# A change to a kernel

A Trainium2 kernel in Tile. Each change is traced through the code before it is run; then its result is given, and at the end why.

## The inputs

From the reference program:

~~~python
kernel_name = 'mk_flamingo_gated_d1_seqx_r2_0bf9e9'
~~~

The reference program's inputs, by name, type and shape:

~~~text
x: float32 [16, 256, 1024]
ctx_512: float32 [16, 256, 256]
g_xattn: float32 [1]
g_ffn: float32 [1]
L0_ffn_w_cls: float32 [64, 1024]
L0_ffn_bias: float32 [64]
L0_ffn_w_gate_up: float32 [32, 1024, 1024]
L0_ffn_w_down: float32 [32, 512, 1024]
~~~

## The kernel

This version passes the check below.

~~~python
import math
from contextlib import ExitStack
import concourse.bacc as bacc
import concourse.bass as bass
import concourse.tile as tile
from concourse import bass_utils, mybir
from concourse._compat import with_exitstack
F16 = mybir.dt.float16
F32 = mybir.dt.float32
I32 = mybir.dt.int32
AF = mybir.ActivationFunctionType
ALU = mybir.AluOpType
AX = mybir.AxisListType
PSUM = bass.MemoryType.PSUM
DRAM = bass.MemoryType.DRAM
P = 128
B, S, H = 16, 256, 1024
CT = 256
QH, KV, D, G = 32, 8, 32, 4
T = B * S
NT = T // P
E, Z, TOPK = 32, 32, 8
NE = E + Z
I = 512
CAP = 512
NB = CAP // P
HC = H // P
IC = I // P
ROW = H + E
WS = 64.0
SIZES = (128, 160, 192, 256, 320, 384, 448, 512)
EPS = 1e-5
TUNE = dict(man=0, fp=0, hint=1, pc=((0, 3, 3, 2), (2, 2, 2, 2), (1, 3, 3, 1)), c0=2, post=4, hi=(), lo=(), r=(0, 0), q=(1, 1),
            lx=-16, lc=-16, lk=-12, ls=(-14, -13, -12, -11), ln=(-10, -6), lh=(-8, -2), ll=(-7, -1),
            mn=(8, 0), mt=(10, 0), mp=(10, 4), F=16, sv=3, sw=4,
            rs=(35, 36, 37, 39), rn=(40, 47), rh=(43, 49), rl=(44, 50), rg=(54, 54), rnv=(), lnv=(), lhv=(), rhv=(), dup=0,
            rt=(55, 55, 56, 56, 57, 57, 57, 58), zw=-3, zz=-2,
            cl=(8, 9, 40), cv=(70,) * 12, st=30)
@with_exitstack
def block_kernel(ctx, tc, x, ctxv, g_xattn, g_ffn, w_cls, bias, w_gu, w_dn, out, nb=B, moe=True, ne=E):
    nc = tc.nc
    xf = x.rearrange("b s h -> (b s) h")
    cp = ctx.enter_context(tc.tile_pool(name="cp", bufs=1))
    dp = ctx.enter_context(tc.tile_pool(name="dp", bufs=1, space=DRAM))
    sp = ctx.enter_context(tc.tile_pool(name="shared", bufs=1))
    stg = [sp.tile([P, 4096], F32, name=f"stg{i}") for i in range(3)]
    wg = [sp.tile([P, 8192], F16, name=f"wg{i}") for i in range(3)]
    wd = [sp.tile([P, 8192], F16, name=f"wd{i}") for i in range(2)]
    xb = [sp.tile([P, 8192], F16, name=f"xb{i}") for i in range(2)]
    xg = dp.tile([T + P, ROW], F32, name="xg")
    cum = dp.tile([E * NT, P], F32, name="cum")
    tg = cp.tile([P, 2], F32, name="tg")
    gscale = cp.tile([P, 1], F32, name="gscale")
    incl = cp.tile([P, NT + 1, E], F32, name="incl")
    sloti = cp.tile([P, NB], I32, name="sloti")
    slot = cp.tile([P, NB], F32, name="slot")
    erowi = cp.tile([P, E], I32, name="erowi")
    erow = cp.tile([P, E], F32, name="erow")
    actx = ExitStack()
    if TUNE["man"]:
        actx.enter_context(tc.manual_schedule())
    atp = actx.enter_context(tc.tile_pool(name="atp", bufs=1))
    p2 = actx.enter_context(tc.tile_pool(name="p2", bufs=2))
    p3 = actx.enter_context(tc.tile_pool(name="p3", bufs=3))
    ps_s = actx.enter_context(tc.tile_pool(name="ps_s", bufs=2, space=PSUM))
    ps_t = actx.enter_context(tc.tile_pool(name="ps_t", bufs=2, space=PSUM))
    ps_o = actx.enter_context(tc.tile_pool(name="ps_o", bufs=1, space=PSUM))
    ps_m = actx.enter_context(tc.tile_pool(name="ps_m", bufs=1, space=PSUM))
    ones_h = atp.tile([P, P], F16, name="ones_h")
    tri = atp.tile([P, P], F16, name="tri")
    ident = atp.tile([P, P], F16, name="ident")
    bias_b = atp.tile([P, NE], F32, name="bias_b")
    bcol = atp.tile([E, B + 1], F32, name="bcol")
    wch = atp.tile([P, HC, NE], F16, name="wch")
    wcl = atp.tile([P, HC, NE], F16, name="wcl")
    mhalf = atp.tile([P, 2], F32, name="mhalf")
    qsrcs = [stg[0].bitcast(F16)[:, i * 4096 : i * 4096 + 4096].rearrange("p (h c) -> p h c", h=QH) for i in range(2)]
    ksrcs = [stg[1].bitcast(F16)[:, i * 2048 : i * 2048 + 2048].rearrange("p (j k c) -> p j k c", j=2, k=KV)
             for i in range(2)]
    cts = [stg[1][:, 2048 + i * 512 : 2560 + i * 512].rearrange("p (j k d) -> p j k d", j=2, k=KV) for i in range(2)]
    xn1 = stg[1][:, 3072:]
    pfs = [stg[2][:, i * 1024 : i * 1024 + 1024].rearrange("p (g s) -> p g s", g=G) for i in range(4)]
    qTs = [w.rearrange("p (h s) -> p h s", h=QH) for w in wg]
    quarters = [w[:, i * 2048 : i * 2048 + 2048] for w in wd for i in range(4)]
    phs = [quarters[i].rearrange("p (k g s) -> p k g s", k=2, g=G) for i in (0, 2, 4)]
    pls = [quarters[i].rearrange("p (k g s) -> p k g s", k=2, g=G) for i in (1, 3, 5)]
    kT2 = atp.tile([P, KV, S], F16, name="kT2")
    kTs = [quarters[6].rearrange("p (k s) -> p k s", k=KV), quarters[7].rearrange("p (k s) -> p k s", k=KV), kT2]
    xts = [w.bitcast(F32)[:, i * 2048 : i * 2048 + 2048].rearrange("p (j h) -> p j h", j=2) for w in xb for i in range(2)]
    vs = [atp.tile([P, 2, KV, 2, D + 1], F16, name=f"vv{i}") for i in range(3)]
    ISQ = 1.0 / math.sqrt(D)
    LAST = nb - 1
    state = {}
    events = []
    def at(when, fn, sub=5):
        events.append((when, sub, len(events), fn))
    def constants():
        nc.gpsimd.memset(mhalf, -0.5)
        for i in range(2):
            nc.gpsimd.memset(ksrcs[i][:, :, :, 96:128], 0.0)
            nc.gpsimd.memset(ksrcs[i][:, :, :, 96:97], 1.0)
        for i in range(2):
            nc.gpsimd.memset(qsrcs[i][:, :, 64:128], 0.0)
        nc.gpsimd.memset(ones_h, 1.0)
        nc.gpsimd.affine_select(tri, ones_h, pattern=[[1, P]], compare_op=ALU.is_ge,
                                fill=0.0, base=0, channel_multiplier=-1)
        nc.gpsimd.affine_select(ident, tri, pattern=[[-1, P]], compare_op=ALU.is_ge,
                                fill=0.0, base=0, channel_multiplier=1)
        for vv in vs:
            nc.gpsimd.memset(vv[:, :, :, 0, D : D + 1], 1.0)
            nc.gpsimd.memset(vv[:, :, :, 1, D : D + 1], 0.0)
        nc.gpsimd.iota(sloti, pattern=[[P, NB]], base=0, channel_multiplier=1)
        nc.gpsimd.iota(erowi, pattern=[[NT, E]], base=0, channel_multiplier=0)
    def gates():
        nc.sync.dma_start(tg[:, 0:1], g_xattn.rearrange("(o n) -> o n", o=1).to_broadcast([P, 1]))
        nc.sync.dma_start(tg[:, 1:2], g_ffn.rearrange("(o n) -> o n", o=1).to_broadcast([P, 1]))
        nc.sync.dma_start(bias_b, bias.rearrange("(o n) -> o n", o=1).to_broadcast([P, NE]))
        nc.scalar.activation(tg, tg, AF.Tanh)
    def router_weights():
        wc = stg[2][:NE, :H]
        h16, l16 = [stg[2][:NE, H + 512 * i : H + 512 * i + 512].bitcast(F16) for i in range(2)]
        nc.sync.dma_start(wc, w_cls)
        nc.scalar.mul(h16, wc, WS)
        nc.vector.scalar_tensor_tensor(l16, wc, WS, h16, op0=ALU.mult, op1=ALU.subtract)
        nc.sync.dma_start_transpose(wch, h16)
        nc.sync.dma_start_transpose(wcl, l16)
    def zeros():
        zt = wg[2].bitcast(F32)[:, :ROW]
        nc.gpsimd.memset(zt, 0.0)
        nc.sync.dma_start(xg[T:, :], zt)
        nc.sync.dma_start(out[T:, :], zt[:, :H])
        nc.vector.memset(incl[:, 0], 0.0)
        nc.vector.memset(bcol[:, 0:1], 0.0)
        nc.vector.tensor_scalar_mul(gscale, tg[:, 1:2], 1.5 / WS)
        nc.vector.tensor_copy(slot, sloti)
        nc.vector.tensor_copy(erow, erowi)
    def split_lo(eng, lo, full, hi):
        eng.tensor_sub(lo, full, hi)
    def norm(eng, xn, x, r, nm):
        if eng is nc.scalar:
            eng.activation(xn, x, AF.Identity, bias=nm, scale=r)
        else:
            eng.tensor_scalar(xn, x, r, nm, op0=ALU.mult, op1=ALU.add)
    def layernorm(s, xt, when, t0, tagp):
        def stats(j):
            if j == 0:
                s[tagp + "st"] = p2.tile([P, 2, 2, 6], F32, tag=tagp + "st", name="st")
            for c in range(2):
                nc.vector.bn_stats(s[tagp + "st"][:, j, c, :], xt[:, j, c * 512 : c * 512 + 512])
        def power():
            mv = s[tagp + "mv"] = p2.tile([P, 2, 2], F32, tag=tagp + "mv", name="mv")
            for j in range(2):
                nc.vector.bn_aggr(mv[:, j, :], s[tagp + "st"][:, j])
            v = s[tagp + "v"] = p2.tile([P, 2], F32, tag=tagp + "v", name="v")
            nc.vector.tensor_scalar_add(v, mv[:, :, 1], EPS)
            y = s[tagp + "r"] = p2.tile([P, 2], F32, tag=tagp + "y", name="y")
            nc.gpsimd.tensor_tensor(y, v, mhalf, op=ALU.pow)
        def newton():
            v, y = s[tagp + "v"], s[tagp + "r"]
            t = p2.tile([P, 2], F32, tag=tagp + "t", name="t")
            nc.vector.scalar_tensor_tensor(t, y, -0.5, y, op0=ALU.mult, op1=ALU.mult)
            nc.vector.tensor_mul(t, t, v)
            nc.vector.scalar_tensor_tensor(y, t, 1.5, y, op0=ALU.add, op1=ALU.mult)
            nm = s[tagp + "nm"] = p2.tile([P, 2], F32, tag=tagp + "m", name="nm")
            nc.vector.scalar_tensor_tensor(nm, s[tagp + "mv"][:, :, 0], -1.0, y, op0=ALU.mult, op1=ALU.mult)
        at(when + t0[0], lambda: stats(0))
        at(when + t0[1], lambda: stats(1))
        at(when + t0[2], power)
        at(when + t0[3], newton)
    def stage_load(b):
        xt, ct, ks = xts[b % 4], cts[b % 2], ksrcs[b % 2]
        vv, kT, qT = vs[b % 3], kTs[b % 3], qTs[b % 3]
        s = state[b] = dict(xt=xt, vv=vv, kT=kT, qT=qT)
        fast = b == 0
        def fetch_x():
            for j in range(2):
                nc.sync.dma_start(xt[:, j], x[b, j * P : j * P + P])
        def fetch_c():
            nc.sync.dma_start(ct.rearrange("p j k d -> p j (k d)"), ctxv[b].rearrange("(j p) c -> p j c", p=P))
        def keys():
            nc.scalar.copy(vv[:, :, :, 0, :D], ct)
            nc.vector.tensor_sub(vv[:, :, :, 1, :D], ct, vv[:, :, :, 0, :D])
            nc.vector.tensor_copy(ks[:, :, :, 0:32], vv[:, :, :, 0, :D])
            nc.vector.tensor_copy(ks[:, :, :, 32:64], vv[:, :, :, 0, :D])
            nc.vector.tensor_copy(ks[:, :, :, 64:96], vv[:, :, :, 1, :D])
            for j in range(2):
                nc.sync.dma_start_transpose(kT[:, :, j * P : j * P + P], ks[:, j].rearrange("p k c -> p (k c)"))
        def scaled(j):
            eng = nc.vector if fast and j or j in TUNE["lnv"] else nc.scalar
            norm(eng, xn1, xt[:, j], s["ar"][:, j : j + 1], s["anm"][:, j : j + 1])
        def high(j):
            xn = xn1.rearrange("p (h d) -> p h d", h=QH)
            if fast and j or j in TUNE["lhv"]:
                nc.vector.tensor_copy(qsrcs[j][:, :, 0:32], xn)
            else:
                nc.scalar.copy(qsrcs[j][:, :, 0:32], xn)
        def low(j):
            xn = xn1.rearrange("p (h d) -> p h d", h=QH)
            qs = qsrcs[j]
            split_lo(nc.vector if fast else [nc.vector, nc.gpsimd][TUNE["q"][j]], qs[:, :, 32:64], xn, qs[:, :, 0:32])
            if not TUNE["dup"]:
                nc.vector.tensor_copy(qs[:, :, 64:96], qs[:, :, 0:32])
            for c in range(4):
                nc.sync.dma_start_transpose(qT[:, c * 8 : c * 8 + 8, j * P : j * P + P],
                                            qs[:, c * 8 : c * 8 + 8, :].rearrange("p h c -> p (h c)"))
            if TUNE["dup"]:
                nc.sync.dma_start(qT[64:96, :, j * P : j * P + P], qT[0:32, :, j * P : j * P + P])
        L = 16 * b
        at(L + TUNE["lx"], fetch_x)
        at(L + TUNE["lc"], fetch_c)
        layernorm(s, xt, L, TUNE["ls"], "a")
        at(L + TUNE["lk"], keys)
        for j in range(2):
            at(L + TUNE["ln"][j], lambda j=j: scaled(j))
            at(L + TUNE["lh"][j], lambda j=j: high(j))
            at(L + TUNE["ll"][j], lambda j=j: low(j))
    def stage_max(b):
        s = state[b]
        qT, kT = s["qT"], s["kT"]
        def maxima(q, j, h2):
            if h2 == 0 and j == 0:
                s["rm"] = p2.tile([P, 2, 16], F32, tag="rm", name="rm")
            sc = ps_s.tile([P, 2, S], F32, tag="sc", name="sc")
            for u in range(2):
                h = 16 * q + 2 * h2 + u
                nc.tensor.matmul(sc[:, u, :], qT[:96, h, j * P : j * P + P], kT[:96, h // G, :],
                                 start=True, stop=True)
            nc.vector.reduce_max(s["rm"][:, j, 2 * h2 : 2 * h2 + 2], sc, axis=AX.X)
        def negate(q):
            rmh = p2.tile([P, 2, 16], F16, tag="rmh", name="rmh")
            nc.vector.tensor_scalar_mul(rmh, s["rm"], -1.0)
            s["rmh"] = rmh
        def turn(q):
            rmT = s["rmT"] = ps_m.tile([16, 2, P], F16, tag="m", name="rmT")
            for j in range(2):
                nc.tensor.transpose(rmT[:, j, :], s["rmh"][:, j, :], ident)
        def place(q):
            rmS = p2.tile([16, 2, P], F16, tag="rmS", name="rmS")
            nc.vector.tensor_copy(rmS, s["rmT"])
            nc.sync.dma_start(qT[96:97, 16 * q : 16 * q + 16, :], rmS.rearrange("h j s -> h (j s)"))
        M = 16 * b
        for q in range(2):
            for j in range(2):
                for h2 in range(8):
                    n = 16 * q + 8 * j + h2
                    at(M + n // 2, lambda q=q, j=j, h2=h2: maxima(q, j, h2), 1 + 2 * (n % 2))
            at(M + 8 * q + TUNE["mn"][0], lambda q=q: negate(q), TUNE["mn"][1])
            at(M + 8 * q + TUNE["mt"][0], lambda q=q: turn(q), TUNE["mt"][1])
            at(M + 8 * q + TUNE["mp"][0], lambda q=q: place(q), TUNE["mp"][1])
    def stage_soft(b):
        s = state[b]
        qT, kT, vv, xt = s["qT"], s["kT"], s["vv"], s["xt"]
        def scores(i):
            c, k = i // 2, i % 2
            st = s["st", i] = ps_t.tile([P, G, S], F32, tag="st", name="st")
            for u in range(2):
                nc.tensor.matmul(st[:, 2 * u : 2 * u + 2, :], kT[:97, c, k * P : k * P + P],
                                 qT[:97, c * G + 2 * u : c * G + 2 * u + 2, :], start=True, stop=True)
        def probs(i):
            c, k = i // 2, i % 2
            n = KV * b + c
            pf, ph, pl, st = pfs[(2 * n + k) % 4], phs[n % 3], pls[n % 3], s.pop(("st", i))
            nc.scalar.activation(pf, st, AF.Exp, scale=ISQ)
            if i in TUNE["hi"]:
                nc.vector.tensor_copy(ph[:, k], pf)
            else:
                nc.scalar.activation(ph[:, k], st, AF.Exp, scale=ISQ)
            split_lo(nc.vector if i in TUNE["lo"] else nc.gpsimd, pl[:, k], pf, ph[:, k])
        def values(c):
            n3 = (KV * b + c) % 3
            ph, pl = phs[n3], pls[n3]
            o = s["o"] = ps_o.tile([P, 2, G, D + 1], F32, tag="o", name="o")
            for j in range(2):
                for g in range(G):
                    n = 0
                    for a, w in ((ph, 0), (ph, 1), (pl, 0)):
                        for k in range(2):
                            nc.tensor.matmul(o[:, j, g, :], a[:, k, g, j * P : j * P + P], vv[:, k, c, w, :],
                                             start=n == 0, stop=n == 5)
                            n += 1
        def weigh(c):
            o = s["o"]
            rc = p3.tile([P, 2, G], F32, tag="rc", name="rc")
            nc.vector.reciprocal(rc, o[:, :, :, D])
            t1 = s["t1"] = p2.tile([P, 2, G, D], F32, tag="t1", name="t1")
            nc.vector.tensor_mul(t1, o[:, :, :, :D], rc.unsqueeze(3).to_broadcast([P, 2, G, D]))
        def add(c):
            cs = slice(c * P, c * P + P)
            nc.vector.scalar_tensor_tensor(xt[:, :, cs], s["t1"].rearrange("p j g d -> p j (g d)"), tg[:, 0:1],
                                           xt[:, :, cs], op0=ALU.mult, op1=ALU.add)
        def store():
            nc.sync.dma_start(out[b * S : b * S + S, :].rearrange("(j p) h -> p j h", p=P), xt)
        F = 16 * b + TUNE["F"]
        for i in range(16):
            at(F + i - 1, lambda i=i: scores(i), 2)
            at(F + i, lambda i=i: probs(i), 2)
        for c in range(KV):
            at(F + 2 * c + TUNE["sv"], lambda c=c: values(c), 4)
            at(F + 2 * c + TUNE["sw"], lambda c=c: weigh(c), 2)
            at(F + 2 * c + TUNE["sw"], lambda c=c: add(c), 4)
        at(F + 14 + TUNE["sw"] + (1 if b < LAST else TUNE["st"]), store)
    def stage_route(b):
        s = state[b]
        x1 = s["xt"]
        last = b == LAST
        s["rw"], s["hT"], s["xn"] = [None] * 2, [None] * 2, [None] * 2
        def scaled(j):
            s["xn"][j] = p3.tile([P, H], F32, tag="xh", name="xn2")
            eng = nc.vector if last and j or j in TUNE["rnv"] else nc.scalar
            norm(eng, s["xn"][j], x1[:, j], s["br"][:, j : j + 1], s["bnm"][:, j : j + 1])
        def high(j):
            rw = s["rw"][j] = p2.tile([P, H], F32, tag="row", name="row")
            if j in TUNE["rhv"]:
                nc.vector.tensor_copy(rw.bitcast(F16)[:, :H], s["xn"][j])
            else:
                nc.scalar.copy(rw.bitcast(F16)[:, :H], s["xn"][j])
        def low(j):
            row = s["rw"][j].bitcast(F16)
            split_lo(nc.vector if last else [nc.vector, nc.gpsimd][TUNE["r"][j]], row[:, H : 2 * H], s["xn"][j], row[:, :H])
            hT = s["hT"][j] = p3.tile([P, 2 * HC, P], F16, tag="xh", name="hT")
            for u in range(2):
                nc.sync.dma_start_transpose(hT[:, u * HC : u * HC + HC, :], row[:, u * H : u * H + H])
            t = 2 * b + j
            nc.sync.dma_start(xg[t * P : t * P + P, :H], s["rw"][j])
        def logits(j):
            if j == 0:
                s["lg"] = ps_m.tile([P, 2, NE], F32, tag="m", name="lg")
            n = 0
            for c in range(HC):
                for u, w in ((0, wch), (0, wcl), (1, wch)):
                    nc.tensor.matmul(s["lg"][:, j], s["hT"][j][:, u * HC + c], w[:, c, :],
                                     start=n == 0, stop=n == 3 * HC - 1)
                    n += 1
        def softmax():
            lg = s["lg"]
            mx = p2.tile([P, 2], F32, tag="mx", name="mx")
            nc.vector.reduce_max(mx, lg, axis=AX.X)
            nc.vector.tensor_scalar_mul(mx, mx, -1.0 / WS)
            s["mx"] = mx
        def exps():
            lg, mx = s["lg"], s["mx"]
            sc = s["sc"] = p2.tile([P, 2, NE], F32, tag="scr", name="scr", bufs=1)
            se = s["se"] = p2.tile([P, 2], F32, tag="se", name="se")
            for j in range(2):
                nc.scalar.activation(sc[:, j], lg[:, j], AF.Exp, bias=mx[:, j : j + 1], scale=1.0 / WS,
                                     accum_out=se[:, j : j + 1])
        def scored():
            sc, se = s["sc"], s["se"]
            nc.vector.reciprocal(se, se)
            nc.vector.tensor_mul(sc, sc, se.unsqueeze(2).to_broadcast([P, 2, NE]))
            zz = s["zz"] = p2.tile([P, 2, NE], F32, tag="zz", name="zz", bufs=1)
            nc.vector.tensor_add(zz, sc, bias_b.unsqueeze(1).to_broadcast([P, 2, NE]))
        def topk():
            zz = s["zz"]
            m8 = p2.tile([P, 2, 8], F32, tag="m8", name="m8")
            zr = p2.tile([P, 2, NE], F32, tag="zr", name="zr", bufs=1)
            for j in range(2):
                nc.vector.max(m8[:, j], zz[:, j])
            for j in range(2):
                nc.vector.match_replace(zr[:, j], m8[:, j], zz[:, j], -3e38)
            mk = s["mk"] = p2.tile([P, 2, NE], F16, tag="mk", name="mk", bufs=1)
            nc.vector.tensor_tensor(mk, zr, zz, op=ALU.not_equal)
        def counts():
            mk = s["mk"]
            cT = ps_m.tile([E, 2, P], F32, tag="m", name="cT")
            nc.tensor.matmul(cT[:, 0], mk[:, 0, :E], tri, start=True, stop=True)
            nc.tensor.matmul(cT[:, 1], mk[:, 0, :E], ones_h, start=True, stop=False)
            nc.tensor.matmul(cT[:, 1], mk[:, 1, :E], tri, start=False, stop=True)
            cS = p2.tile([E, 2, P], F32, tag="cS", name="cS", bufs=1)
            nc.vector.tensor_scalar_add(cS, cT, bcol[:, b : b + 1])
            nc.vector.tensor_copy(bcol[:, b + 1 : b + 2], cS[:, 1, P - 1 : P])
            nc.sync.dma_start(cum.rearrange("(e j) p -> e j p", j=NT)[:, 2 * b : 2 * b + 2, :], cS)
        def totals():
            mk = s["mk"]
            tt = ps_m.tile([P, 2, E], F32, tag="m", name="tt")
            nc.tensor.matmul(tt[:, 0], ones_h, mk[:, 0, :E], start=True, stop=True)
            for j in range(2):
                nc.tensor.matmul(tt[:, 1], ones_h, mk[:, j, :E], start=j == 0, stop=j == 1)
            nc.vector.tensor_add(incl[:, 2 * b + 1 : 2 * b + 3, :], tt,
                                 incl[:, 2 * b : 2 * b + 1, :].to_broadcast([P, 2, E]))
        def chosen():
            sc = s["sc"]
            nc.vector.tensor_mul(sc, sc, s["mk"])
            sm = s["sm"] = p2.tile([P, 2, 2], F32, tag="sm", name="sm")
            nc.vector.reduce_sum(sm, sc.rearrange("p j (a e) -> p j a e", a=2), axis=AX.X)
            f = s["f"] = p2.tile([P, 2], F32, tag="f", name="f")
            nc.vector.scalar_tensor_tensor(f, sm[:, :, 0], 1e-20, sm[:, :, 1], op0=ALU.add, op1=ALU.add)
            nc.vector.reciprocal(f, f)
        def weights():
            sm, f = s["sm"], s["f"]
            g = p2.tile([P, 2], F32, tag="gz", name="g")
            nc.vector.scalar_tensor_tensor(g, sm[:, :, 1], 1.5, f, op0=ALU.mult, op1=ALU.mult)
            nc.vector.tensor_scalar_mul(f, f, gscale)
            nc.vector.scalar_tensor_tensor(f, g, 1.0, f, op0=ALU.add, op1=ALU.mult)
            wt = p2.tile([P, 2, E], F32, tag="wt", name="wt")
            nc.vector.tensor_mul(wt, s["sc"][:, :, :E], f.unsqueeze(2).to_broadcast([P, 2, E]))
            nc.sync.dma_start(xg[b * S : b * S + S, H:].rearrange("(j p) e -> p j e", p=P), wt)
        R = 16 * b
        layernorm(s, x1, R, TUNE["rs"], "b")
        for j in range(2):
            at(R + TUNE["rn"][j], lambda j=j: scaled(j))
            at(R + TUNE["rh"][j], lambda j=j: high(j))
            at(R + TUNE["rl"][j], lambda j=j: low(j))
            at(R + TUNE["rg"][j], lambda j=j: logits(j))
        for fn, when in zip((softmax, exps, scored, topk, counts, totals, chosen, weights), TUNE["rt"]):
            at(R + when, fn)
    ex = {}
    def load(e, q):
        if q < 2:
            t = stg[q].rearrange("p (c a f) -> p c a f", c=HC, a=2)
            for a in range(2):
                nc.sync.dma_start(t[:, :, a, :], w_gu[e].rearrange("(c p) f -> p c f", p=P)[
                    :, :, a * I + q * 256 : a * I + q * 256 + 256])
        else:
            nc.sync.dma_start(stg[2].rearrange("p (c h) -> p c h", c=IC),
                              w_dn[e].rearrange("(c p) h -> p c h", p=P))
    def convert(e):
        for q in range(3):
            w = wd[e % 2] if q == 2 else wg[(1 + 2 * e + q) % 3]
            ex.setdefault(e, {}).setdefault("w", []).append(w)
            for k in range(4):
                src = stg[q][:, k * 1024 : k * 1024 + 1024]
                h = w[:, k * 1024 : k * 1024 + 1024]
                l = w[:, 4096 + k * 1024 : 5120 + k * 1024]
                nc.scalar.mul(h, src, WS)
                nc.vector.scalar_tensor_tensor(l, src, WS, h, op0=ALU.mult, op1=ALU.subtract)
                if k == 3 and 0 < e < ne - 1:
                    load(e + 1, q)
                yield
    at(-100, constants)
    at(-100, gates, 6)
    at(TUNE["zw"], router_weights)
    at(TUNE["zz"], zeros)
    for b in range(nb):
        stage_load(b)
        stage_max(b)
        stage_soft(b)
        stage_route(b)
    side = convert(0)
    if moe:
        for q in range(3):
            at(16 * nb + TUNE["cl"][q], lambda q=q: load(0, q))
        for when in TUNE["cv"]:
            at(16 * nb + when, lambda: next(side))
    for _, _, _, fn in sorted(events, key=lambda v: v[:3]):
        fn()
    actx.close()
    if not moe:
        return
    mp = ctx.enter_context(tc.tile_pool(name="mpool", bufs=1))
    tp = ctx.enter_context(tc.tile_pool(name="tpool", bufs=2))
    rp = ctx.enter_context(tc.tile_pool(name="rpool", bufs=3))
    ap = ctx.enter_context(tc.tile_pool(name="apool", bufs=1))
    ps_g = ctx.enter_context(tc.tile_pool(name="ps_g", bufs=2, space=PSUM))
    ps_y = ctx.enter_context(tc.tile_pool(name="ps_y", bufs=1, space=PSUM))
    ctx.enter_context(tc.manual_schedule())
    jt = mp.tile([P, NB, E], F32, name="jt")
    ridx = mp.tile([P, NB, E], I32, name="ridx")
    cmp1 = mp.tile([P, NB, NT], F16, name="cmp1")
    def locate(e0, e1):
        es = slice(e0, e1)
        n = e1 - e0
        if n == 1:
            nc.vector.tensor_tensor(cmp1, incl[:, 1:, e0].unsqueeze(1).to_broadcast([P, NB, NT]),
                                    slot.unsqueeze(2).to_broadcast([P, NB, NT]), op=ALU.is_le)
            nc.vector.reduce_sum(jt[:, :, e0], cmp1, axis=AX.X)
        else:
            for bk in range(NB):
                cmp = tp.tile([P, NT, n], F16, tag="cg", name="cmp")
                nc.vector.tensor_scalar(cmp, incl[:, 1:, es], slot[:, bk : bk + 1], None, op0=ALU.is_le)
                nc.vector.reduce_sum(jt[:, bk, es], cmp.rearrange("p j e -> p e j"), axis=AX.X)
        nc.vector.tensor_scalar_min(jt[:, :, es], jt[:, :, es], float(NT - 1))
        nc.vector.tensor_add(ridx[:, :, es], jt[:, :, es], erow[:, es].unsqueeze(1).to_broadcast([P, NB, n]))
    nbf = mp.tile([1, 2, E], F32, name="nbf")
    nbi = mp.tile([1, 2, E], I32, name="nbi")
    def sizes():
        for i, steps in enumerate((range(P, CAP, P), SIZES[:-1])):
            k = len(steps)
            lim = tp.tile([1, k], F32, tag="tk", name="lim")
            for n, v in enumerate(steps):
                nc.gpsimd.memset(lim[:, n : n + 1], float(v))
            gt = tp.tile([1, E, k], F32, tag="cg", name="gt")
            nc.vector.tensor_tensor(gt, incl[0:1, NT].unsqueeze(2).to_broadcast([1, E, k]),
                                    lim.unsqueeze(1).to_broadcast([1, E, k]), op=ALU.is_gt)
            nc.vector.reduce_sum(nbf[:, i], gt, axis=AX.X)
        nc.vector.tensor_copy(nbi, nbf)
    ET = mybir.EngineType
    ENGINES = (ET.PE, ET.Activation, ET.DVE, ET.Pool, ET.SP)
    FETCHERS = (ET.Pool, ET.SP)
    def reg(e, i, engines, n):
        return nc.values_load(nbi[0:1, i, e : e + 1], engines=engines, min_val=0, max_val=n - 1)
    def index(v, engines):
        return {k: v for k in engines}
    def seek(e):
        cg = tp.tile([P, NB, P], F32, tag="cg", name="cg")
        for bk in range(NB):
            nc.gpsimd.indirect_dma_start(
                out=cg[:, bk], out_offset=None, in_=cum,
                in_offset=bass.IndirectOffsetOnAxis(ap=ridx[:, bk, e : e + 1], axis=0),
                bounds_check=E * NT - 1, oob_is_err=False)
        ex.setdefault(e, {})["cg"] = cg
    def find(e):
        cg = ex[e]["cg"]
        nc.vector.tensor_tensor(cg, cg, slot.unsqueeze(2).to_broadcast([P, NB, P]), op=ALU.is_le)
        tk = tp.tile([P, NB], F32, tag="tk", name="tk")
        nc.vector.reduce_sum(tk, cg, axis=AX.X)
        nc.vector.scalar_tensor_tensor(tk, jt[:, :, e], float(P), tk, op0=ALU.mult, op1=ALU.add)
        pd = tp.tile([P, NB], F32, tag="pd", name="pd")
        nc.vector.tensor_scalar(pd, tk, float(T), slot[:, 0:1], op0=ALU.is_ge, op1=ALU.mult)
        ti = tp.tile([P, NB], I32, tag="ti", name="ti", bufs=4)
        nc.vector.tensor_add(ti, tk, pd)
        ex[e]["ti"] = ti
    def fetch(e):
        s = ex[e]
        xT = xb[e % 2].rearrange("p (c t) -> p c t", c=2 * HC)
        sw = tp.tile([P, NB], F32, tag="sw", name="sw", bufs=3)
        s.update(xT=xT, sw=sw)
        for arm in tc.Switch(index(reg(e, 0, FETCHERS, NB), FETCHERS), NB):
            gs = []
            def weight(bk):
                nc.gpsimd.tensor_copy(sw[:, bk : bk + 1], gs[bk][:, H + e : H + e + 1])
            for bk in range(arm + 1):
                if bk == 3:
                    weight(0)
                g = rp.tile([P, ROW], F32, tag="g", name="g")
                nc.gpsimd.indirect_dma_start(
                    out=g, out_offset=None, in_=xg,
                    in_offset=bass.IndirectOffsetOnAxis(ap=s["ti"][:, bk : bk + 1], axis=0),
                    bounds_check=T + P - 1, oob_is_err=False)
                gh = g.bitcast(F16)
                for u in range(2):
                    nc.sync.dma_start_transpose(xT[:, u * HC : u * HC + HC, bk * P : bk * P + P],
                                                gh[:, u * H : u * H + H])
                gs.append(g)
            for bk in range(1 if arm == 3 else 0, arm + 1):
                weight(bk)
    def down(e, bk, M, y, cs=range(IC)):
        s = ex[e]
        dh = s["w"][2][:, :4096].rearrange("p (c h) -> p c h", c=IC)
        dl = s["w"][2][:, 4096:].rearrange("p (c h) -> p c h", c=IC)
        bs = slice(bk * P, bk * P + M)
        for c in cs:
            for i, (a, w) in enumerate(((ah, dh), (ah, dl), (al, dh))):
                for hf in range(2):
                    nc.tensor.matmul(y[:M, hf], a[:, c, bs], w[:, c, hf * 512 : hf * 512 + 512],
                                     start=c == 0 and i == 0, stop=c == IC - 1 and i == 2)
        if IC - 1 not in cs:
            return
        ys = tp.tile([P, H], F32, tag="ys", name="ys")
        nc.scalar.activation(ys[:M, :512], y[:M, 0], AF.Copy, scale=s["sw"][:M, bk : bk + 1])
        nc.vector.tensor_scalar_mul(ys[:M, 512:], y[:M, 1], s["sw"][:M, bk : bk + 1])
        nc.gpsimd.indirect_dma_start(
            out=out, out_offset=bass.IndirectOffsetOnAxis(ap=s["ti"][:M, bk : bk + 1], axis=0),
            in_=ys[:M], in_offset=None, compute_op=ALU.add)
    yt = [ps_y.tile([P, 2, 512], F32, name=f"y{i}") for i in range(2)]
    ah = ap.tile([P, IC, CAP], F16, name="ah")
    al = ap.tile([P, IC, CAP], F16, name="al")
    def expert(e, N, side):
        s = ex[e]
        xT = s["xT"]
        wh = [w[:, :4096].rearrange("p (c a f) -> p c a f", c=HC, a=2) for w in s["w"][:2]]
        wl = [w[:, 4096:].rearrange("p (c a f) -> p c a f", c=HC, a=2) for w in s["w"][:2]]
        def up(g, j, a, ts):
            fs = slice((j % 2) * P, (j % 2) * P + P)
            m = 0
            for c in range(HC):
                for w, u in ((wh, 0), (wh, 1), (wl, 0)):
                    nc.tensor.matmul(g[:, ts], w[j // 2][:, c, a, fs], xT[:, u * HC + c, ts],
                                     start=m == 0, stop=m == 3 * HC - 1)
                    m += 1
        pieces = TUNE["pc"][min(N // 64 - 1, 3) - 1]
        first = []
        if e == 0:
            first = [[ps_g.tile([P, CAP], F32, tag=f"g{a}", name="g") for a in range(2)] for j in range(2)]
            for t in range(0, N, P):
                for j in range(2):
                    for a in range(2):
                        up(first[j][a], j, a, slice(t, min(t + P, N)))
        for j in range(IC):
            gu = first[j] if j < len(first) else []
            for a in range(len(gu), 2):
                g = ps_g.tile([P, CAP], F32, tag=f"g{a}", name="g")
                up(g, j, a, slice(0, N))
                gu.append(g)
            for _ in range(pieces[j]):
                next(side, None)
            sl = tp.tile([P, CAP], F32, tag="sl", name="sl")
            nc.scalar.activation(sl[:, :N], gu[0][:, :N], AF.Silu, scale=1.0 / WS)
            nc.vector.scalar_tensor_tensor(sl[:, :N], gu[1][:, :N], 1.0 / WS, sl[:, :N], op0=ALU.mult, op1=ALU.mult)
            nc.vector.tensor_copy(ah[:, j, :N], sl[:, :N])
            split_lo(nc.vector, al[:, j, :N], sl[:, :N], ah[:, j, :N])
        n = (N + P - 1) // P
        for bk in range(1, n):
            down(e, bk, min(P, N - bk * P), yt[(n - bk) % 2])
        down(e, 0, P, yt[0], range(TUNE["c0"]))
    locate(0, 1)
    seek(0)
    locate(1, 2)
    find(0)
    sizes()
    fetch(0)
    if ne > 1:
        for q in range(3):
            load(1, q)
    seek(1)
    find(1)
    fetch(1)
    locate(2, E)
    seek(2)
    find(2)
    seek(3)
    ex[0]["na"] = reg(0, 1, ENGINES, len(SIZES))
    for e in range(ne):
        if e + 1 < ne:
            ex[e + 1]["na"] = reg(e + 1, 1, ENGINES, len(SIZES))
        for arm in tc.Switch(index(ex[e]["na"], ENGINES), len(SIZES), hint=f"size{e}" if e and TUNE["hint"] else None):
            if e + 1 < ne:
                ex.setdefault(e + 1, {}).pop("w", None)
            side = convert(e + 1) if e + 1 < ne else iter(())
            expert(e, SIZES[arm], side)
        if e + 2 < ne and TUNE["fp"] == 0:
            fetch(e + 2)
        if e + 1 < ne and TUNE["hint"]:
            tc.switch_hint(index(ex[e + 1]["na"], ENGINES), len(SIZES), f"size{e + 1}")
        for i in range(TUNE["post"]):
            next(side, None)
        if e + 2 < ne and TUNE["fp"] == 1:
            fetch(e + 2)
        down(e, 0, P, yt[0], range(TUNE["c0"], IC))
        for _ in side:
            pass
        if e + 3 < ne:
            find(e + 3)
        if e + 4 < ne:
            seek(e + 4)
        del ex[e]
def kernel(x, ctx_512, g_xattn, g_ffn, L0_ffn_w_cls, L0_ffn_bias, L0_ffn_w_gate_up, L0_ffn_w_down, nb=B, moe=True, ne=E):
    arrays = {
        "x": x, "ctx_512": ctx_512, "g_xattn": g_xattn, "g_ffn": g_ffn, "w_cls": L0_ffn_w_cls,
        "bias": L0_ffn_bias, "w_gate_up": L0_ffn_w_gate_up, "w_down": L0_ffn_w_down,
    }
    nc = bacc.Bacc("TRN2", target_bir_lowering=False, num_devices=1)
    ap = {k: nc.dram_tensor(k, v.shape, F32, kind="ExternalInput").ap() for k, v in arrays.items()}
    out = nc.dram_tensor("out", (T + P, H), F32, kind="ExternalOutput").ap()
    with tile.TileContext(nc) as tc:
        block_kernel(tc, ap["x"], ap["ctx_512"], ap["g_xattn"], ap["g_ffn"], ap["w_cls"], ap["bias"],
                     ap["w_gate_up"], ap["w_down"], out, nb=nb, moe=moe, ne=ne)
    res = bass_utils.run_bass_kernel_spmd(nc, [arrays], core_ids=[0])
    return res.results[0]["out"][:T].reshape(B, S, H)
~~~

## The check

Each version is built for the chip and then run in the instruction-level simulator with its race detector on. The run must end, and the outputs must be finite and agree with the reference within bounds. A version can fail by a data race, a semaphore race, a deadlock, NaN or inf, wrong values, a read of memory that it has not written, or a refusal by the build. The simulator fills memory that was never written with NaN and refuses most reads of bytes that still belong to an earlier tile. Tile gives a tile its slot at its first write; tiles of one tag take their slots in the order in which the code first writes them, while other ready work may be reordered; a deadlock over slots is found when the kernel is built.

## Change 1, to the kernel above

~~~diff
--- before.py
+++ after.py
@@ -35,7 +35,7 @@
             mn=(8, 0), mt=(10, 0), mp=(10, 4), F=16, sv=3, sw=4,
             rs=(35, 36, 37, 39), rn=(40, 47), rh=(43, 49), rl=(44, 50), rg=(54, 54), rnv=(), lnv=(), lhv=(), rhv=(), dup=0,
             rt=(55, 55, 56, 56, 57, 57, 57, 58), zw=-3, zz=-2,
-            cl=(8, 9, 40), cv=(70,) * 12, st=30)
+            cl=(8, 9, 40), cv=(70,) * 12, cm=(71, 71), out0=0, st=30)
 @with_exitstack
 def block_kernel(ctx, tc, x, ctxv, g_xattn, g_ffn, w_cls, bias, w_gu, w_dn, out, nb=B, moe=True, ne=E):
     nc = tc.nc
@@ -442,6 +442,8 @@
             at(16 * nb + TUNE["cl"][q], lambda q=q: load(0, q))
         for when in TUNE["cv"]:
             at(16 * nb + when, lambda: next(side))
+        for q, when in enumerate(TUNE["cm"]):
+            at(16 * nb + when, lambda q=q: load(1, q), 8)
     for _, _, _, fn in sorted(events, key=lambda v: v[:3]):
         fn()
     actx.close()
@@ -499,41 +501,46 @@
                 in_offset=bass.IndirectOffsetOnAxis(ap=ridx[:, bk, e : e + 1], axis=0),
                 bounds_check=E * NT - 1, oob_is_err=False)
         ex.setdefault(e, {})["cg"] = cg
-    def find(e):
-        cg = ex[e]["cg"]
-        nc.vector.tensor_tensor(cg, cg, slot.unsqueeze(2).to_broadcast([P, NB, P]), op=ALU.is_le)
+    def find(e, bs=slice(0, NB)):
+        s = ex[e]
+        cg, n = s["cg"], bs.stop - bs.start
+        if bs.start == 0:
+            s["ti"] = tp.tile([P, NB], I32, tag="ti", name="ti", bufs=4)
+        nc.vector.tensor_tensor(cg[:, bs], cg[:, bs], slot[:, bs].unsqueeze(2).to_broadcast([P, n, P]), op=ALU.is_le)
         tk = tp.tile([P, NB], F32, tag="tk", name="tk")
-        nc.vector.reduce_sum(tk, cg, axis=AX.X)
-        nc.vector.scalar_tensor_tensor(tk, jt[:, :, e], float(P), tk, op0=ALU.mult, op1=ALU.add)
+        nc.vector.reduce_sum(tk[:, bs], cg[:, bs], axis=AX.X)
+        nc.vector.scalar_tensor_tensor(tk[:, bs], jt[:, bs, e], float(P), tk[:, bs], op0=ALU.mult, op1=ALU.add)
         pd = tp.tile([P, NB], F32, tag="pd", name="pd")
-        nc.vector.tensor_scalar(pd, tk, float(T), slot[:, 0:1], op0=ALU.is_ge, op1=ALU.mult)
-        ti = tp.tile([P, NB], I32, tag="ti", name="ti", bufs=4)
-        nc.vector.tensor_add(ti, tk, pd)
-        ex[e]["ti"] = ti
-    def fetch(e):
+        nc.vector.tensor_scalar(pd[:, bs], tk[:, bs], float(T), slot[:, 0:1], op0=ALU.is_ge, op1=ALU.mult)
+        nc.vector.tensor_add(s["ti"][:, bs], tk[:, bs], pd[:, bs])
+    def fetch(e, between=lambda: None):
         s = ex[e]
         xT = xb[e % 2].rearrange("p (c t) -> p c t", c=2 * HC)
         sw = tp.tile([P, NB], F32, tag="sw", name="sw", bufs=3)
         s.update(xT=xT, sw=sw)
+        def rows(bk):
+            g = rp.tile([P, ROW], F32, tag="g", name="g")
+            nc.gpsimd.indirect_dma_start(
+                out=g, out_offset=None, in_=xg,
+                in_offset=bass.IndirectOffsetOnAxis(ap=s["ti"][:, bk : bk + 1], axis=0),
+                bounds_check=T + P - 1, oob_is_err=False)
+            gh = g.bitcast(F16)
+            for u in range(2):
+                nc.sync.dma_start_transpose(xT[:, u * HC : u * HC + HC, bk * P : bk * P + P],
+                                            gh[:, u * H : u * H + H])
+            return g
+        def weight(bk, g):
+            nc.gpsimd.tensor_copy(sw[:, bk : bk + 1], g[:, H + e : H + e + 1])
+        g0 = [rows(0)] if e == 0 or TUNE["out0"] else []
+        between()
         for arm in tc.Switch(index(reg(e, 0, FETCHERS, NB), FETCHERS), NB):
-            gs = []
-            def weight(bk):
-                nc.gpsimd.tensor_copy(sw[:, bk : bk + 1], gs[bk][:, H + e : H + e + 1])
-            for bk in range(arm + 1):
+            gs = list(g0)
+            for bk in range(len(gs), arm + 1):
                 if bk == 3:
-                    weight(0)
-                g = rp.tile([P, ROW], F32, tag="g", name="g")
-                nc.gpsimd.indirect_dma_start(
-                    out=g, out_offset=None, in_=xg,
-                    in_offset=bass.IndirectOffsetOnAxis(ap=s["ti"][:, bk : bk + 1], axis=0),
-                    bounds_check=T + P - 1, oob_is_err=False)
-                gh = g.bitcast(F16)
-                for u in range(2):
-                    nc.sync.dma_start_transpose(xT[:, u * HC : u * HC + HC, bk * P : bk * P + P],
-                                                gh[:, u * H : u * H + H])
-                gs.append(g)
+                    weight(0, gs[0])
+                gs.append(rows(bk))
             for bk in range(1 if arm == 3 else 0, arm + 1):
-                weight(bk)
+                weight(bk, gs[bk])
     def down(e, bk, M, y, cs=range(IC)):
         s = ex[e]
         dh = s["w"][2][:, :4096].rearrange("p (c h) -> p c h", c=IC)
@@ -596,18 +603,17 @@
     locate(0, 1)
     seek(0)
     locate(1, 2)
-    find(0)
     sizes()
-    fetch(0)
+    find(0, slice(0, 1))
+    fetch(0, lambda: find(0, slice(1, NB)))
+    locate(2, E)
     if ne > 1:
-        for q in range(3):
+        for q in range(len(TUNE["cm"]), 3):
             load(1, q)
     seek(1)
     find(1)
     fetch(1)
-    locate(2, E)
     seek(2)
-    find(2)
     seek(3)
     ex[0]["na"] = reg(0, 1, ENGINES, len(SIZES))
     for e in range(ne):
@@ -618,6 +624,8 @@
                 ex.setdefault(e + 1, {}).pop("w", None)
             side = convert(e + 1) if e + 1 < ne else iter(())
             expert(e, SIZES[arm], side)
+        if e == 0:
+            find(2)
         if e + 2 < ne and TUNE["fp"] == 0:
             fetch(e + 2)
         if e + 1 < ne and TUNE["hint"]:
~~~

### Trace

**Step 1. Hunks in order.**
- TUNE gains `cm=(71, 71)` and `out0=0`.
- The event list gains `load(1, 0)` and `load(1, 1)` at 16*nb+71, sub 8. They write `stg[0]` and `stg[1]`.
- `find` takes a slice `bs`. It touches `cg`, `tk`, `pd`, `ti`, `jt` and `slot`.
- `fetch` gains `between`, `rows` and `weight(bk, g)`. For e == 0 the first `g` (pool `rp`, tag "g", 3 slots) is allocated before the Switch.
- Preamble: `sizes()` comes before `find(0)`, which is split in two. `locate(2, E)` moves up, only `load(1, 2)` stays, and `find(2)` leaves.
- Loop: `find(2)` runs after expert 0's Switch.

**Step 2. Early loads.** Could `load(1, q)` overwrite `stg[q]` before expert 0 is converted? `cv=(70,) * 12` gives 12 `next(side)` calls, and `convert(0)` has 3 × 4 yields. All reads of `stg` by `convert(0)` are therefore traced at 70, and the loads at 71. For e = 0, `0 < e < ne - 1` is false, so no load comes from inside `convert(0)`. The WAR on `stg` is a tracked dependency. `convert(1)` later reads `stg[0]`, `stg[1]` from these loads and `stg[2]` from `range(2, 3)`. Every piece of expert 1 is loaded once.

**Step 3. Sliced `find`.** For `slice(0, 1)`, n = 1:
- `cg[:, 0:1]` is [P,1,P] and `slot[:, 0:1]` broadcasts to the same shape.
- The reduce writes `tk[:, 0:1]`; `jt[:, 0:1, 0]` is [P,1].
- `pd[:, 0:1]` is written, then `ti[:, 0:1]`.

For `slice(1, 4)`, n = 3: new `tk` and `pd` tiles are written in columns 1:4 and read only there, so no unwritten column is read. `s["ti"]` is allocated only when `bs.start == 0`, so both parts fill one tile. The gather of `rows(0)` reads column 0, and the second part writes columns 1:4, which are disjoint bytes. Arms with bk ≥ 1 read columns written by `between()`, traced before the Switch. The values match the old `find`.

**Step 4. Tag "cg", 2 slots.** `seek(0)` fills `cg0`, which now stays live across `sizes()`. The first `gt` takes the second slot and is released after its `reduce_sum`. Must the second `gt` wait for `cg0`, whose reader `find(0)` is later on the same Vector queue? With slots drawn from a free pool, the second `gt` takes the slot the first one left. Strict rotation would make it a cycle, but a slot comes from whatever is free, so this closes.

`locate(2, E)` writes four `cmp` tiles in turn after `find(0)` is finished. `cg1` is consumed by `find(1)`. Then `seek(2)` and `seek(3)` hold both slots. Expert 0's Switch uses "sl", "ys" and the PSUM tags, not "cg". `find(2)` then frees `cg2`, `find(3)` at the end of trip 0 frees `cg3`, and `seek(4)` takes a slot. There is no shortage.

**Step 5. Tags "ti", "sw", "tk".** "ti" holds ti0, ti1 and ti2 after `find(2)`, then ti3 at the end of trip 0: four slots, four tiles. "sw" holds sw0, sw1 and sw2 in `fetch(2)`: three slots. "tk" serves two `lim` tiles and then short-lived `tk` tiles. `fetch(2)` runs after `find(2)`, so `ex[2]["ti"]` exists. All fit.

**Step 6. Moved `locate(2, E)`.** It writes `jt[:, :, 2:32]` and `ridx[:, :, 2:32]`, while `seek(1)` reads column 1, written by `locate(1, 2)`. `seek(2)` and `seek(3)` follow the move. The order of writer and reader holds.

**Step 7. Tag "g", 3 slots, expert 0.** `g0 = [rows(0)] if e == 0 or TUNE["out0"] else []` gives tile G0 its slot before the Switch. Each arm then reads it through `weight(0, gs[0])`. The arms run as follows:
- Arm 0: the `rows` loop is empty; `weight(0)`.
- Arm 1: rows(1), so two slots; then weights.
- Arm 2: rows(1) and rows(2), so three slots; then weights.
- Arm 3: rows(1) and rows(2) fill all three slots. At bk = 3 `weight(0, gs[0])` runs, and `rows(3)` first writes a fourth `g`.

In the old code G0 was a tile of arm 3 alone. `weight(0)` was its last accessor, so its release lay inside that arm and freed a slot for the fourth gather. Who frees a slot now? G1 and G2 are read by `weight(1)` and `weight(2)` in the closing loop, after `rows(3)` on the same Pool stream. They cannot free one. Only G0 remains.

G0 has one release, dependent on all its accessors, and these now lie in all four arms. An arm is scheduled as a discrete unit and cannot interleave with instructions outside it. A tile born outside and read in every arm is free on every path only after the Switch has joined. A release within arm 3 would be absent when arms 0 to 2 are taken. `rows(3)` would thus need a slot whose release stands behind the Switch containing `rows(3)`. That is a cycle over slots, found at build, whatever the data choose at run time.

**Step 8. Limit of step 7.** Arm 3 is traced last, and its `weight(0)` precedes `rows(3)`, so every accessor of G0 is already traced by then. A builder that drops the release right after the last traced accessor would let arm 3 proceed. The lines placing a release relative to a Switch are not printed. The Trainium skill does not say. The finding is likely, not certain.

**Step 9. Remaining accesses in `fetch`.** `rows(0)` writes `xT` columns 0:128 of `xb[0]`, and the arms write the others. Two streams of crossbar transposes corrupt each other, as the Trainium skill's DMA page warns; here all are issued from `nc.sync`, one stream. `weight` runs on GpSimd, SBUF to SBUF, which is legal. The count register is loaded after `between()`, from `nbi` written in `sizes()`. For e ≥ 1, `out0=0` leaves `g0` empty, and the arm code equals the old one.

**Step 10. Weighing.** Values, shapes and orderings check out, and no race or unwritten read appears. The one place where a resource falls short is arm 3 of expert 0's `fetch`: four `g` tiles over three slots, with the only candidate for release now owned outside the Switch. The forecast is a slot deadlock found at build. A pass remains quite possible if that release is placed at the last accessor inside arm 3, directly after `weight(0, gs[0])`.

Verdict before the run: it deadlocks (chance of passing: 42 in 100).

### Result

The version deadlocked.

~~~text
DeadlockException: Deadlock detected!
Tile g_13914 (needed by I-13917, InstDMACopy from kernel.py::523) is waiting for a slot of tag 'g' (without tag= or offset=, a tile's tag is its name) of pool 'rpool' (bufs=3); all of that tag's slots are held by g_13852, g_13901, g_13907.
If the tiles on a line above must be live at the same time, raise bufs= for their tag or give some of them another tag.
  line 653, in kernel: with tile.TileContext(nc) as tc:
~~~

## Trying a fix

Step 7 found this: `g_13852` is likely G0, and `g_13901`, `g_13907` arm 3's next two gathers; the waiting DMA is `rows(3)` with `bufs=3`. G0 needs a slot outside tag `g`. Tag `ys`, idle until expert 0, costs 256 bytes per partition.

~~~diff
--- before.py
+++ after.py
@@ -519,6 +519,6 @@
         sw = tp.tile([P, NB], F32, tag="sw", name="sw", bufs=3)
         s.update(xT=xT, sw=sw)
-        def rows(bk):
-            g = rp.tile([P, ROW], F32, tag="g", name="g")
+        def rows(bk, pool=rp, tag="g"):
+            g = pool.tile([P, ROW], F32, tag=tag, name="g")
             nc.gpsimd.indirect_dma_start(
                 out=g, out_offset=None, in_=xg,
@@ -532,5 +532,5 @@
         def weight(bk, g):
             nc.gpsimd.tensor_copy(sw[:, bk : bk + 1], g[:, H + e : H + e + 1])
-        g0 = [rows(0)] if e == 0 or TUNE["out0"] else []
+        g0 = [rows(0, tp, "ys")] if e == 0 or TUNE["out0"] else []
         between()
         for arm in tc.Switch(index(reg(e, 0, FETCHERS, NB), FETCHERS), NB):
~~~

Arm 3 of expert 0 then holds only G1, G2 and G3 in the three `g` slots, while G0 sits in `ys` and is released after the Switch, before `down` needs that tag. The two `ys` slots grow from 4096 to 4224 bytes, about 203.2 KiB in all by the printed tiles, under the roughly 208 KiB usable. A later slot or race fault that the build never reached remains the main risk. Chance of passing: 83 in 100.

The patched version passed the check.

The run confirms that taking G0 off tag "g" removes the deadlock and that the enlarged "ys" slots fit; `out0=1` was not tried, nor was the patched version run on a chip. It cures the fault: the early gather stays ahead of the Switch, for 256 bytes per partition and one "ys" slot held through it. An alternative is to call `weight(0, g0[0])` before the Switch and have the arms skip it.

## Why change 1 failed

The deciding rule is that a slot taken before a `tc.Switch` by a tile read in its arms is not free for a gather inside those arms. The slot count and the tiles that still held the slots are in the message. That the release comes only after the Switch has joined is inferred; the passing run does not show it, since there G0 is off the tag wherever its release falls. Before the change every `g` tile was allocated inside its arm, so `weight(0)` could free a slot there for the fourth gather.

On a chip. The build stops while the instructions are being ordered, so no program exists and nothing reaches a chip.

The trace in hindsight. The forecast was right, and step 7 decided it. Its placing of the release rested on a guess about the builder, as step 8 said; the result settles that `weight(0, gs[0])` in arm 3 did not free the slot. Step 4's doubt about "cg" under strict rotation is settled too, since the patched version keeps `sizes()` between `seek(0)` and `find(0, slice(0, 1))` and passes. No second fault showed.

To carry over. When a tile's first write, which takes its slot, is moved ahead of a `tc.Switch` while its last read stays in the arms, count the slots of its tag in the largest arm with that tile held throughout. An in-arm read that used to free a slot before the next allocation may no longer do so.
